# A change to a kernel

A Trainium2 kernel in raw Bass. Each change is traced through the code before it is run; then its result is given, and at the end why.

## The inputs

From the reference program:

~~~python
kernel_name = 'mk_prb_d1_jaxref_r4_37ef63'
_drawn_inputs = setup_inputs
def setup_inputs(seed: int=0):
    np.random.seed(seed)
    _w = jnp.asarray
    def _L0_attn_setup():
        import jax, jax.numpy as jnp
        import numpy as np
        B, S, E, H = (4, 1024, 256, 16)
        D = E // H
        def _xavier(key, out_f, in_f):
            lim = float(np.sqrt(6.0 / (in_f + out_f)))
            return jax.random.uniform(key, (out_f, in_f), jnp.float32, -lim, lim)
        def _feature_map(t):
            return jax.nn.elu(t) + 1.0
        key = jax.random.key(seed)
        ks = jax.random.split(key, 9)
        x = jax.random.normal(ks[0], (B, S, E), jnp.float32)
        Wq = _xavier(ks[1], E, E)
        Wk = _xavier(ks[2], E, E)
        Wv = _xavier(ks[3], E, E)
        Wo = _xavier(ks[4], E, E)
        bq = jnp.zeros((E,), jnp.float32)
        bk = jnp.zeros((E,), jnp.float32)
        bv = jnp.zeros((E,), jnp.float32)
        bo = jnp.zeros((E,), jnp.float32)
        return {'x': x, 'Wq': Wq, 'bq': bq, 'Wk': Wk, 'bk': bk, 'Wv': Wv, 'bv': bv, 'Wo': Wo, 'bo': bo}
    _L0_attn_in = _L0_attn_setup()
    def _L0_ffn_setup():
        import jax, jax.numpy as jnp
        import numpy as np
        N, T, D = (4, 1024, 256)
        NUM_EXPERTS = 8
        EXPERT_CAP = 2.0
        MLP_RATIO = 4
        HIDDEN = MLP_RATIO * D
        key = jax.random.key(seed)
        k1, k2, k3, k4 = jax.random.split(key, 4)
        x = jax.random.normal(k1, (N, T, D), dtype=jnp.float32)
        gate_w = jax.random.truncated_normal(k2, -2.0, 2.0, (D, NUM_EXPERTS), dtype=jnp.float32) * 0.02
        w1 = jax.random.normal(k3, (NUM_EXPERTS, D, HIDDEN), dtype=jnp.float32) * 0.02
        w2 = jax.random.normal(k4, (NUM_EXPERTS, HIDDEN, D), dtype=jnp.float32) * 0.02
        return {'x': x, 'gate_w': gate_w, 'w1': w1, 'w2': w2}
    _L0_ffn_in = _L0_ffn_setup()
    _d = {'L0_attn_x': _L0_attn_in['x'], 'L0_attn_Wq': _L0_attn_in['Wq'], 'L0_attn_bq': _L0_attn_in['bq'], 'L0_attn_Wk': _L0_attn_in['Wk'], 'L0_attn_bk': _L0_attn_in['bk'], 'L0_attn_Wv': _L0_attn_in['Wv'], 'L0_attn_bv': _L0_attn_in['bv'], 'L0_attn_Wo': _L0_attn_in['Wo'], 'L0_attn_bo': _L0_attn_in['bo'], 'L0_ffn_gate_w': _L0_ffn_in['gate_w'], 'L0_ffn_w1': _L0_ffn_in['w1'], 'L0_ffn_w2': _L0_ffn_in['w2']}
    _x0 = _d['L0_attn_x']
    _d['L0_attn_x'] = jax.random.normal(jax.random.fold_in(jax.random.key(seed), 1), (16, 1024, 256), dtype=_x0.dtype)
    del _x0
    return _d
def setup_inputs(seed=0):
    import zlib
    import numpy as np
    out = dict(_drawn_inputs(seed))
    spreads = {'L0_attn_bq': (0.0, 0.8),
     'L0_attn_bk': (0.0, 0.8),
     'L0_attn_bv': (0.0, 0.1),
     'L0_attn_bo': (0.0, 0.1)}
    factors = {'L0_attn_Wq': 7.54, 'L0_attn_Wk': 4.179}
    for name, (base, spread) in spreads.items():
        noise = np.random.default_rng([zlib.crc32(name.encode()), seed]).standard_normal(out[name].shape)
        drawn = base * np.exp(spread * noise) if base else spread * noise
        out[name] = jnp.asarray(drawn.astype(out[name].dtype))
    for name, factor in factors.items():
        out[name] = (out[name] * factor).astype(out[name].dtype)
    return out
~~~

## The kernel

This version passes the check below. Parts that the changes do not touch are left out, as marked.

~~~python
from contextlib import ExitStack
import concourse.bass as bass
from concourse import mybir
ALU = mybir.AluOpType
ACT = mybir.ActivationFunctionType
F32 = mybir.dt.float32
F16 = mybir.dt.float16
BF16 = mybir.dt.bfloat16
U32 = mybir.dt.uint32
I32 = mybir.dt.int32
AX = mybir.AxisListType
ds = bass.ds
P = 128
S = 1024
D = 256
E = 8
HID = 1024
CAP = 2 * S // E
HD = 16
NT = S // P
DC = D // P
HC = HID // P
HALF = NT // 2
XSCALE = 2.0 ** 11
EXP_MASK = 0x7F800000
TOP = 8
class Counts:
    def __init__(self):
        self.of = {}
    def add(self, sem, per, step, credit):
        self.of[sem.name] = (per, step, credit)
        return sem
    def at(self, sem, n, k=0):
        per, step, credit = self.of[sem.name]
        return n * (per * step) + (k + 1 + credit) * step
    def credit(self, sem):
        per, step, credit = self.of[sem.name]
        return credit * step
def held(eng, value):
    return value if isinstance(value, int) else eng.to_reg(value)
def block_program(nc, x, Wq, bq, Wk, bk, Wv, bv, Wo, bo, gate_w, w1, w2, out, table, mix, acc):
# ... lines 42 to 44 left out
    XR = 3
# ... lines 46 to 53 left out
    HEADS = D // HD
    QUAD = 32
    x_rows = x.rearrange("n (j p) d -> n p j d", p=P)
# ... lines 57 to 70 left out
    with ExitStack() as whole:
# ... lines 72 to 74 left out
        at, credit = counts.at, counts.credit
        def event(name, per=1, step=1, credit=0):
            return counts.add(sem(name), per, step, credit)
        def sb_in(ctx):
            return lambda name, shape, dt: ctx.enter_context(nc.sbuf_tensor(name, shape, dt))
# ... lines 80 to 86 stand in the diff
        scales = sb("scales", [P, E, 5], F32)
        consts = event("consts")
# ... lines 89 to 94 left out
        anti = sb("anti", [P, P], F32)
# ... lines 96 to 137 left out
        def weight_high(act, load, r, i):
            act.wait_ge(part_in[r], at(part_in[r], load))
            act.wait_ge(cur_done, at(cur_done, load))
            nc.scalar.activation(part_dst(i, 0, r), staged(r), ACT.Copy,
                                 scale=cur[i][:, 2 + r // 2:3 + r // 2]).then_inc(whi_done, 1)
# ... lines 143 to 243 left out
        with ExitStack() as ctx:
            sb, ps = sb_in(ctx), ps_in(ctx)
            xring = sb("xring", [P, XR, NT, D], F32)
            x2ring = sb("x2ring", [P, 2, NT, D], F32)
# ... lines 248 to 256 left out
            minus_half = sb("minus_half", [P, NT], F32)
            xm = sb("xm", [P, HALF, D], F32)
# ... lines 259 to 265 stand in the diff
            wq = sb("wq", [P, 2, DC, D], F16)
            wkv = sb("wkv", [P, 2, DC, 2 * D], F16)
            wg = sb("wg", [P, 2, DC, E], F16)
            woT = sb("woT", [P, DC, D], F32)
            bqT = sb("bqT", [P, DC], F32)
# ... lines 271 to 277 stand in the diff
            winv = sb("winv", [P, 3], F32)
            winv_neg = sb("winv_neg", [P, 3], F32)
            head_mask = sb("head_mask", [P, P], F32)
            ek = sb("ek", [P, 2, D], F32)
            phik = sb("phik", [P, 4, D], F32)
            kv1 = sb("kv1", [P, 4, 2 * DC, P + 1], F32)
            eps = sb("eps", [P, 1], F32)
            bqT_neg = sb("bqT_neg", [P, DC], F32)
            bqT_one = sb("bqT_one", [P, DC], F32)
# ... lines 287 to 295 left out
            ksz = sb("ksz", [P, DC, HEADS + QUAD], F32)
            spread = sb("spread", [P, NT, DC, P], BF16)
# ... lines 298 to 300 left out
            bias_hi = qz[0][:, 0, 0:D].bitcast(F16)
# ... lines 302 to 312 left out
            rowno = sb("rowno", [P, 1], I32)
            rowbit = sb("rowbit", [P, 3, 2], I32)
            rowpart = sb("rowpart", [P, 2, 3], F32)
            pE = ps("pE", [P, 512])
            pP = [ps(f"pP{i}", [P, 512]) for i in range(2)]
            pG = ps("pG", [P, 2, HALF, 64])
            pKV = ps("pKV", [P, 512])
            pQ = ps("pQ", [P, 512])
            pD = ps("pD", [P, 512])
            pO = ps("pO", [P, 512])
            banks_z = {True: [pE, pD, pE, pD], False: [pD, pKV, pD, pKV]}
            banks_o = {True: [pO, pE, pO, pD], False: [pO, pG, pO, pG]}
            banks_mo, banks_kv = {True: pD, False: pP[0]}, {True: pD, False: pP[1]}
# ... lines 326 to 333 stand in the diff
            x2_in = event("x2_in", step=16)
            zero_out = event("zero_out", step=16)
# ... lines 336 to 380 left out
            piece_in = [event(f"piece_in{i}", per=PIECES // 2, step=16) for i in range(2)]
# ... lines 382 to 384 left out
            off_step = event("off_step")
# ... lines 386 to 414 stand in the diff
                        piece = n * (PIECES // 2) + q // 2
                        value = held(sp, at(piece_done[i], n, q // 2 - 1))
                        sp.wait_ge(consts, 1)
                        sp.wait_ge(piece_done[i], value)
                        if i == 0:
                            dst, src = wpiece[:, 0, :], w1_rows[ds(piece * P, P), :]
                        else:
                            dst = wpiece[:, 1, :].rearrange("p (r d) -> p r d", r=4)
                            src = w2_rows[ds(piece * (4 * P), 4 * P), :].rearrange("(r p) d -> p r d", p=P)
                        sp.dma_start(dst, src).then_inc(piece_in[i], 16)
# ... lines 425 to 456 left out
                def body(n, s1, s2, load, load2, scan, nxt):
# ... lines 458 to 492 left out
                    if s1:
                        sp.dma_start(
                            acc_rows[ds(n, 1)].rearrange("o p j d -> p (o j) d"),
                            zeros[:, :].unsqueeze(1).to_broadcast([P, NT, D])).then_inc(zero_out, 16)
# ... lines 497 to 502 left out
                    if s2:
# ... lines 504 to 509 stand in the diff
                        (NB - 2, NB - 1, True, True, False, True, False), (NB - 1, NB, True, True, False, True, False),
                        (NB, NB + LAG - 1, False, True, False, True, False),
                        (NB + LAG - 1, NB + LAG, False, True, False, False, False)]:
                    if hi - lo == 1:
                        if lo == NB - 2:
# ... lines 515 to 528 left out
                for h in range(2):
# ... lines 530 to 532 left out
                    value = held(sp, at(mix_out[h], NB - 1))
                    sp.wait_ge(consts, 1)
                    sp.wait_ge(mix_out[h], value)
# ... lines 536 to 571 stand in the diff
                    pool.wait_ge(aggr_done, value)
                    g.tensor_scalar(veps[:, :], moments[:, :, 1], 1e-5, None, ALU.add).then_inc(veps_done, 1)
                    pool.wait_ge(veps_done, at(veps_done, n))
                    pool.wait_ge(rstd_done, at(rstd_done, n, -1))
                    g.tensor_tensor(rpow[:, :], veps[:, :], minus_half[:, :], ALU.pow).then_inc(rpow_done, 1)
                def centre(n, j):
# ... lines 578 to 580 left out
                        pool.wait_ge(lo_done, at(lo_done, n, j - HALF))
                    g.tensor_scalar(xm[:, j % HALF, :], xring[:, n % XR, j, :], moments[:, j, 0:1], None, ALU.subtract).then_inc(xm_done, 1)
# ... lines 583 to 592 stand in the diff
                    pool.wait_ge(kv_turned, at(kv_turned, m, -1))
                    g.tensor_copy(kvs[:, :, :], kvring[:, ds(m % QR, 1), :, :].rearrange("p o c t -> p (o c) t")).then_inc(kvs_done, 1)
                    value = held(pool, at(kvs_done, m))
                    pool.wait_ge(consts, 1)
                    pool.wait_ge(kvs_done, value)
                    for c in range(DC):
                        g.tensor_tensor(kvm[:, c, :], kvs[:, c, 0:P], head_mask[:, :], ALU.mult).then_inc(kvm_done, 1)
                        first = HEADS + c * (P // HD)
                        g.tensor_scalar(ksz[:, c, first:first + P // HD], head_mask[:, :].rearrange("p (b i) -> p b i", i=HD)[:, :, 0],
                                        kvs[:, c, P:P + 1], None, ALU.mult).then_inc(kvm_done, 1)
                def add_bo(m, u):
                    pool.wait_ge(x2_in, at(x2_in, m))
                    tiles = x2ring[:, ds(m % 2, 1), 2 * u:2 * u + 2, :].rearrange("p o j d -> p (o j) d")
                    g.tensor_tensor(tiles, tiles, bo_all[:, :].unsqueeze(1).to_broadcast([P, 2, D]), ALU.add).then_inc(bo_done, 1)
                for n in range(NB):
# ... lines 608 to 612 left out
                    if n < NB - 1:
# ... lines 614 to 619 stand in the diff
                        pool.wait_ge(sc_step, at(sc_step, 0, 0))
                        g.partition_all_reduce(ewall[:, :, :].rearrange("p a e -> p (a e)"),
                                               ewmax[:, :, :].rearrange("p a e -> p (a e)"), P,
                                               bass.bass_isa.ReduceOp.max).then_inc(sc_fold, 1)
# ... lines 624 to 632 left out
                    add_bo(NB - 1, u)
# ... lines 634 to 647 stand in the diff
                    if jj == 0:
# ... lines 649 to 651 left out
                    a.activation(xhl[h][:, jj, 0, :, :].rearrange("p c t -> p (c t)"), xm[:, j % HALF, :], ACT.Copy,
                                            scale=rstd[:, j:j + 1]).then_inc(hi_done, 1)
                def keys(n, j):
                    act.wait_ge(proj, at(proj, n, j))
                    act.wait_ge(k_done, at(k_done, n, j - 2))
                    a.activation(ek[:, j % 2, :], pP[j % 2][:, 0:D], ACT.Relu, scale=winv_neg[:, 2:3]).then_inc(kneg_done, 1)
                    act.wait_ge(kv_used, at(kv_used, n, j - 4))
                    a.activation(kv1[:, j % 4, :, 0:P], pP[j % 2][:, :].rearrange("p (c t) -> p c t", c=2 * DC),
                                 ACT.Copy, scale=winv[:, 2:3]).then_inc(kv_done, 1)
                    act.wait_ge(kneg_done, at(kneg_done, n, j))
                    a.activation(ek[:, j % 2, :], ek[:, j % 2, :], ACT.Exp, scale=-1.0).then_inc(ek_done, 1)
                def queries(n, u):
# ... lines 664 to 666 left out
                    a.activation(eq[:, u % 2, :], pQ[:, :], ACT.Relu, scale=winv_neg[:, 0:1], bias=bqT_neg[:, c:c + 1]).then_inc(qneg_done, 1)
                    a.activation(qraw[:, u % 2, :], pQ[:, :], ACT.Identity, scale=winv[:, 0:1], bias=bqT_one[:, c:c + 1]).then_inc(qraw_done, 1)
                    act.wait_ge(qneg_done, at(qneg_done, n, u))
                    a.activation(eq[:, u % 2, :], eq[:, u % 2, :], ACT.Exp, scale=-1.0).then_inc(eq_done, 1)
                def gate_exp(n, h):
                    act.wait_ge(gsub_done, at(gsub_done, n, h))
                    a.activation(gexp[:, h, :, :], gsub[:, h, :, :], ACT.Exp, scale=winv[:, 1:2]).then_inc(gexp_done, 1)
                def sums_out(n):
                    act.wait_ge(kv_used, at(kv_used, n, NT - 1))
                    a.activation(kvring[:, n % QR, :, :].rearrange("p c t -> p (c t)"), pKV[:, 0:DC * (P + 1)], ACT.Copy).then_inc(kv_out, 1)
                def shift(m):
                    act.wait_ge(den, at(den, m))
                    a.activation(dd[:, :], pE[:, 0:P], ACT.Identity, bias=eps[:, 0:1]).then_inc(shifted, 1)
                def blocks_out(m, alone=False):
                    act.wait_ge(kv_turned, at(kv_turned, m))
                    a.activation(kvT[:, :, :].rearrange("p c t -> p (c t)"), banks_kv[not alone][:, 0:DC * P], ACT.Copy).then_inc(kvT_done, 1)
# ... lines 683 to 692 stand in the diff
                        if j < HALF:
# ... lines 694 to 730 left out
            def _(dve):
# ... lines 732 to 734 left out
                def stats_of(n, j):
                    if j == 0:
                        dve.wait_ge(x_in, at(x_in, n))
                    last = v.bn_stats(stats[:, j, :], tile_of(n, j))
                    if j == NT - 1:
                        last.then_inc(stat_done, 1)
                def moments_of(n):
                    value = held(dve, at(veps_done, n, -1))
                    dve.wait_ge(consts, 1)
                    dve.wait_ge(veps_done, value)
                    if not (isinstance(n, int) and n == 0):
                        value = held(dve, at(xm_done, n, -1))
                        dve.wait_ge(consts, 1)
                        dve.wait_ge(xm_done, value)
                    value = held(dve, at(stat_done, n))
                    dve.wait_ge(consts, 1)
                    dve.wait_ge(stat_done, value)
# ... lines 752 to 805 stand in the diff
                    dve.wait_ge(rpow_done, at(rpow_done, n))
                    v.tensor_scalar(rstd[:, :], rpow[:, :], XSCALE, None, ALU.mult).then_inc(rstd_done, 1)
                def low(n, j):
                    h, jj = divmod(j, HALF)
                    if j == 0:
                        dve.wait_ge(rstd_done, at(rstd_done, n))
                    dve.wait_ge(hi_done, at(hi_done, n, j))
                    v.scalar_tensor_tensor(
                        out=xhl[h][:, jj, 1, :, :].rearrange("p c t -> p (c t)"), in0=xm[:, j % HALF, :],
                        scalar=rstd[:, j:j + 1], in1=xhl[h][:, jj, 0, :, :].rearrange("p c t -> p (c t)"),
                        op0=ALU.mult, op1=ALU.subtract).then_inc(lo_done, 1)
                def gate_max(n, h):
                    dve.wait_ge(gated, at(gated, n, h))
                    v.tensor_reduce(gmax[:, h, :], pG[:, h, :, 0:E], AX.X, ALU.max).then_inc(gmax_done, 1)
                    dve.wait_ge(gmax_done, at(gmax_done, n, h))
                    v.tensor_tensor(gsub[:, h, :, :], pG[:, h, :, 0:E],
                                                 gmax[:, h, :].unsqueeze(2).to_broadcast([P, HALF, E]), ALU.subtract).then_inc(gsub_done, 1)
                def gate_probs(n, h):
                    dve.wait_ge(gexp_done, at(gexp_done, n, h))
                    v.tensor_reduce(gsum[:, h, :], gexp[:, h, :, :], AX.X, ALU.add).then_inc(gsum_done, 1)
# ... lines 826 to 850 left out
                def split_rest(m):
# ... lines 852 to 856 left out
                    v.tensor_tensor(zpart[:, 2, :], zrest[:, :], zpart[:, 1, :], ALU.subtract).then_inc(zsplit, 1)
                def divide(m, u, alone=False):
# ... lines 859 to 861 left out
                    v.tensor_tensor(qz[h][:, c, :], q, banks_z[not alone][u][:, :], ALU.mult).then_inc(qz_done, 1)
                def add_x(m, u, alone=False):
# ... lines 864 to 866 left out
                    v.tensor_tensor(tiles, tiles, pair(banks_o[not alone][u]), ALU.add).then_inc(mix_done, 1)
                def piece(n, q):
                    i = q % 2
                    dve.wait_ge(piece_in[i], at(piece_in[i], n, q // 2))
                    v.tensor_reduce(piece_max[:, i, ds(n * (PIECES // 2) + q // 2, 1)], wpiece[:, i, :],
                                                     AX.X, ALU.max, apply_absolute_value=True).then_inc(piece_done[i], 1)
                def turned_probs():
                    lanes = slice(0, 2 * rows_of(0))
# ... lines 875 to 880 stand in the diff
                        last = v.tensor_scalar(rowbit[:, k, 1:2], rowno[:, :], rows_of(k), None, ALU.bitwise_and)
                    last.then_inc(off_step, 1)
                    dve.wait_ge(off_step, at(off_step, 0))
                    for k in range(3):
                        v.tensor_scalar(rowpart[:, 0, k:k + 1], rowbit[:, k, 0:1], float(S // E), float(INST[k][0] * S), ALU.mult, ALU.add)
# ... lines 886 to 888 left out
                    v.tensor_tensor(rowoff[:, :], rowpart[:, 0, :], rowpart[:, 1, :], ALU.add).then_inc(off_step, 1)
                def fold_scales():
                    for i in range(2):
                        dve.wait_ge(piece_done[i], at(piece_done[i], PIECE_NB - 1, PIECES // 2 - 1))
                    v.tensor_reduce(ewmax[:, :, :], piece_max[:, :, :].rearrange("p a (e h) -> p a e h", h=2),
                                    AX.X, ALU.max).then_inc(sc_step, 1)
                def weight_scales():
# ... lines 896 to 900 left out
                    bits = ewpow[:, :, :].bitcast(U32)
                    v.tensor_scalar(bits, bits, EXP_MASK, None, ALU.bitwise_and).then_inc(sc_step, 1)
                    dve.wait_ge(sc_step, at(sc_step, 0, 3))
                    v.reciprocal(ewrec[:, :, :].rearrange("p a e -> p (a e)"), ewpow[:, :, :].rearrange("p a e -> p (a e)")).then_inc(sc_step, 1)
                    dve.wait_ge(sc_step, at(sc_step, 0, 4))
                    v.tensor_scalar(scales[:, :, 0], ewpow[:, 0, :], 2.0 ** -14 / XSCALE, None, ALU.mult)
                    v.tensor_scalar(scales[:, :, 1], ewrec[:, 0, :], 2.0 ** 6, None, ALU.mult)
                    v.tensor_scalar(scales[:, :, 2], ewrec[:, 0, :], 2.0 ** 14, None, ALU.mult)
                    v.tensor_scalar(scales[:, :, 3], ewrec[:, 1, :], 2.0 ** 14, None, ALU.mult)
                    v.scalar_tensor_tensor(out=scales[:, :, 4], in0=ewpow[:, 0, :], scalar=2.0 ** -20,
                                           in1=ewpow[:, 1, :], op0=ALU.mult, op1=ALU.mult).then_inc(sc_step, 1)
# ... lines 912 to 920 stand in the diff
                        if s2 and j == 1:
# ... lines 922 to 1004 left out
                    add_x(m + 1, u, True)
# ... lines 1006 to 1018 stand in the diff
                    pe.wait_ge(kv_done, at(kv_done, n, j - 2))
                    cols = slice(jj * P, (jj + 1) * P)
                    t.matmul(pP[j % 2][:, :], bias_lhs[:, :], bias_rows[:, :], start=True, stop=False)
                    terms = [(0, 0), (0, 1), (1, 0)]
                    for k, (a, b) in enumerate(terms):
                        for c in range(DC):
                            last = t.matmul(pP[j % 2][:, :], xT[h][:, a, c, cols], wkv[:, b, c, :], start=False,
                                            stop=k == 2 and c == DC - 1)
                    last.then_inc(proj, 1)
                def gate(n, j):
# ... lines 1029 to 1034 stand in the diff
                        for c in range(DC):
                            last = t.matmul(pG[:, h, jj, 0:E], xT[h][:, a, c, cols], wg[:, b, c, :],
# ... lines 1037 to 1039 left out
                def sum_kv(n, j):
                    pe.wait_ge(k_done, at(k_done, n, j))
# ... lines 1042 to 1047 stand in the diff
                                        skip_group_check=True)
                    last.then_inc(kv_used, 1)
                def q_part(n, u):
                    h, c = divmod(u, DC)
                    if c == 0:
# ... lines 1053 to 1058 stand in the diff
                            last = t.matmul(pQ[:, :], wq[:, b, cc, c * P:(c + 1) * P], xT[h][:, a, cc, :],
# ... lines 1060 to 1101 left out
                def turn_kv(m, alone=False):
                    if not alone:
                        pe.wait_ge(mix_done, at(mix_done, m, -1))
                    for c in range(DC):
                        last = t.transpose(banks_kv[not alone][:, c * P:(c + 1) * P], kvm[:, c, :], ident[:, :])
                    last.then_inc(kv_turned, 1)
                def fold_o(m, alone=False):
                    pe.wait_ge(kvT_done, at(kvT_done, m))
# ... lines 1110 to 1117 stand in the diff
                        project(n, j)
# ... lines 1119 to 1513 left out
~~~

## The check

Each version is built for the chip and then run in the instruction-level simulator with its race detector on. The run must end, and the outputs must be finite and agree with the reference within bounds. A version can fail by a data race, a semaphore race, a deadlock, NaN or inf, wrong values, a read of memory that it has not written, or a refusal by the build. The simulator fills memory that was never written with NaN and refuses most reads of bytes that still belong to an earlier tile.

## Change 1, to the kernel above

~~~diff
--- before.py
+++ after.py
@@ -80,7 +80,6 @@
         def ps_in(ctx):
             return lambda name, shape, dt=F32: ctx.enter_context(nc.psum_tensor(name, shape, dt))
         sb = sb_in(whole)
-        ident16 = sb("ident16", [P, P], F16)
         ident = sb("ident", [P, P], F32)
         picks = sb("picks", [P, NG * E * 2 * 4], U32)
         gains = sb("gains", [P, NG * E * 2 * 4], F32)
@@ -259,7 +258,6 @@
             wraw = xring[:, XR - 1, :, :].rearrange("p (w c) d -> p w c d", c=DC)
             graw = sb("graw", [P, DC, E], F32)
             bias_raw = x2ring[:, 1, 0:2, :].rearrange("p j d -> p (j d)")
-            bias_tmp = x2ring[:, 1, 2:4, :].rearrange("p j d -> p (j d)")
             bias_rows = sb("bias_rows", [P, 2 * D], F16)
             bias_lhs = sb("bias_lhs", [P, P], F16)
             row01 = sb("row01", [P, 1], F32)
@@ -271,7 +269,9 @@
             bo_row = sb("bo_row", [1, D], F32)
             bo_all = sb("bo_all", [P, D], F32)
             wmax = sb("wmax", [P, 5], F32)
-            wmax_all = sb("wmax_all", [P, 5], F32)
+            wmax_row = sb("wmax_row", [5, 1], F32)
+            wmax_diag = sb("wmax_diag", [5, 5], F32)
+            wsc_low = sb("wsc_low", [P, 1], F32)
             wpow = sb("wpow", [P, 3], F32)
             wsc = sb("wsc", [P, 3], F32)
             wrec = sb("wrec", [P, 3], F32)
@@ -326,8 +326,14 @@
             def pair(bank):
                 return (bank[:, :, :, :].rearrange("p a b c -> p (a b c)") if bank is pG else bank[:, :]).rearrange("p (i d) -> p i d", i=2)
             w_in = event("w_in", step=16)
-            wprep = event("wprep")
+            b_in = event("b_in", step=16)
+            wmaxed = event("wmaxed")
             wfold = event("wfold")
+            wdiag = event("wdiag")
+            wscaled = event("wscaled")
+            bias_step = event("bias_step")
+            lhs_done = event("lhs_done")
+            wlow = event("wlow")
             wturn = event("wturn")
             whi = event("whi")
             x_in = event("x_in", step=16)
@@ -386,29 +392,24 @@
             block = ctx.enter_context(nc.Block())
             @block.sync
             def _(sp):
-                for i, w in enumerate((Wq, Wk, Wv, Wo)):
+                sp.dma_start(xring[:, 0, :, :], x_rows[0]).then_inc(x_in, 16)
+                for i, w in ((1, Wk), (2, Wv), (0, Wq), (3, Wo)):
                     sp.dma_start(wraw[:, i, :, :], w.rearrange("(c p) d -> p c d", p=P)).then_inc(w_in, 16)
                 sp.dma_start(graw[:, :, :], gate_w.rearrange("(c p) e -> p c e", p=P)).then_inc(w_in, 16)
                 value = held(sp, at(consts, 0, 0))
                 sp.wait_ge(consts, 1)
                 sp.wait_ge(consts, value)
                 for r in range(2):
-                    sp.dma_start(bias_raw[r:r + 1, 0:D], bk.rearrange("(a n) -> a n", a=1)).then_inc(w_in, 16)
-                    sp.dma_start(bias_raw[r:r + 1, D:2 * D], bv.rearrange("(a n) -> a n", a=1)).then_inc(w_in, 16)
-                sp.dma_start(bo_row[:, :], bo.rearrange("(a n) -> a n", a=1)).then_inc(w_in, 16)
+                    sp.dma_start(bias_raw[r:r + 1, 0:D], bk.rearrange("(a n) -> a n", a=1)).then_inc(b_in, 16)
+                    sp.dma_start(bias_raw[r:r + 1, D:2 * D], bv.rearrange("(a n) -> a n", a=1)).then_inc(b_in, 16)
+                sp.dma_start(bo_row[:, :], bo.rearrange("(a n) -> a n", a=1)).then_inc(b_in, 16)
                 for c in range(DC):
-                    sp.dma_start(bqT[:, c:c + 1], bq[c * P:(c + 1) * P].rearrange("(p a) -> p a", a=1)).then_inc(w_in, 16)
-                sp.dma_start(xring[:, 0, :, :], x_rows[0]).then_inc(x_in, 16)
+                    sp.dma_start(bqT[:, c:c + 1], bq[c * P:(c + 1) * P].rearrange("(p a) -> p a", a=1)).then_inc(b_in, 16)
                 value = held(sp, at(x_in, 0))
                 sp.wait_ge(consts, 1)
                 sp.wait_ge(x_in, value)
                 sp.dma_start(xring[:, 1, :, :], x_rows[1]).then_inc(x_in, 16)
                 sp.dma_start(x2ring[:, 0, :, :], x_rows[0]).then_inc(x2_in, 16)
-                value = held(sp, at(consts, 0, 1))
-                sp.wait_ge(consts, 1)
-                sp.wait_ge(consts, value)
-                sp.wait_ge(wprep, at(wprep, 0, 18))
-                sp.wait_ge(wturn, at(wturn, 0, 3))
                 def pieces(n, which):
                     for q in which:
                         i = q % 2
@@ -504,6 +505,11 @@
                         store_mix(m, 1)
                 for j in range(HALF):
                     turn(0, j)
+                value = held(sp, at(consts, 0, 6))
+                sp.wait_ge(consts, 1)
+                sp.wait_ge(consts, value)
+                sp.wait_ge(bias_step, at(bias_step, 0, 2))
+                sp.wait_ge(wturn, at(wturn, 0, 3))
                 for lo, hi, s1, s2, load, load2, scan in [
                         (0, LAG, True, False, True, False, True), (LAG, PIECE_NB, True, True, True, True, True),
                         (PIECE_NB, NB - 2, True, True, True, True, False),
@@ -536,36 +542,36 @@
             @block.gpsimd
             def _(pool):
                 g = nc.gpsimd
+                g.memset(bias_raw[:, :], 0.0).then_inc(consts, 1)
+                g.memset(ident[:, :], 0.0).then_inc(consts, 1)
+                g.memset(wmax[:, :], 0.0).then_inc(consts, 1)
+                pool.wait_ge(consts, at(consts, 0, 1))
+                g.affine_select(out=ident[:, :], in_=ident[:, :], compare_op=ALU.not_equal, fill=1.0,
+                                base=0, pattern=[[-1, P]], channel_multiplier=1).then_inc(consts, 1)
+                g.memset(kv1[:, :, :, :], 1.0).then_inc(consts, 1)
                 for ev in (*row_out, *mix_out, *piece_done, xm_done, veps_done, rstd_done, *x_turned, kv_done, k_done, kv_used,
                            kv_out, gsub_done, q_proj, qraw_done, q_done, shifted, den, kv_turned, qz_done, mix_done,
                            gel_done, hlo_done, y_mm, y_done, wlo_done, *fin_out):
                     pool.sem_inc(ev, credit(ev))
-                g.memset(bias_raw[:, :], 0.0).then_inc(consts, 1)
+                g.memset(minus_half[:, :], -0.5).then_inc(consts, 1)
                 g.memset(zeros[:, :], 0.0).then_inc(consts, 1)
-                g.memset(ident[:, :], 0.0).then_inc(consts, 1)
-                g.memset(ident16[:, :], 0.0).then_inc(consts, 1)
-                g.memset(head_mask[:, :], 1.0).then_inc(consts, 1)
-                g.memset(minus_half[:, :], -0.5).then_inc(consts, 1)
-                g.iota(rowno[:, :], pattern=[[0, 1]], base=0, channel_multiplier=1).then_inc(consts, 1)
-                g.memset(kv1[:, :, :, :], 1.0).then_inc(consts, 1)
-                g.memset(ksz[:, :, :], 0.0)
-                g.memset(anti[:, :], 0.0)
-                g.memset(wmax[:, :], 0.0).then_inc(consts, 1)
-                pool.wait_ge(consts, at(consts, 0, 8))
-                for m in (ident, ident16):
-                    g.affine_select(out=m[:, :], in_=m[:, :], compare_op=ALU.not_equal, fill=1.0,
-                                              base=0, pattern=[[-1, P]], channel_multiplier=1).then_inc(consts, 1)
-                blocks = head_mask[:, :].rearrange("p (b i) -> p b i", i=HD)
-                g.affine_select(out=blocks, in_=blocks, compare_op=ALU.is_ge, fill=0.0,
-                                          base=0, pattern=[[-HD, P // HD], [0, HD]], channel_multiplier=1).then_inc(consts, 1)
-                pool.wait_ge(consts, at(consts, 0, 11))
-                g.affine_select(out=blocks, in_=blocks, compare_op=ALU.is_ge, fill=0.0,
-                                          base=HD - 1, pattern=[[HD, P // HD], [0, HD]], channel_multiplier=-1).then_inc(consts, 1)
-                pool.wait_ge(consts, at(consts, 0, 12))
-                pool.wait_ge(w_in, at(w_in, 0, 11))
-                g.partition_broadcast(bo_all[:, :], bo_row[:, :], P).then_inc(consts, 1)
-                pool.wait_ge(wprep, at(wprep, 0, 2))
-                g.partition_all_reduce(wmax_all[:, :], wmax[:, :], P, bass.bass_isa.ReduceOp.max).then_inc(wfold, 1)
+                def later_consts():
+                    blocks = head_mask[:, :].rearrange("p (b i) -> p b i", i=HD)
+                    g.memset(ksz[:, :, :], 0.0)
+                    g.memset(anti[:, :], 0.0)
+                    g.memset(head_mask[:, :], 1.0).then_inc(consts, 1)
+                    g.iota(rowno[:, :], pattern=[[0, 1]], base=0, channel_multiplier=1).then_inc(consts, 1)
+                    pool.wait_ge(consts, at(consts, 0, 7))
+                    g.affine_select(out=blocks, in_=blocks, compare_op=ALU.is_ge, fill=0.0,
+                                    base=0, pattern=[[-HD, P // HD], [0, HD]], channel_multiplier=1).then_inc(consts, 1)
+                    pool.wait_ge(consts, at(consts, 0, 9))
+                    g.affine_select(out=blocks, in_=blocks, compare_op=ALU.is_ge, fill=0.0,
+                                    base=HD - 1, pattern=[[HD, P // HD], [0, HD]], channel_multiplier=-1).then_inc(consts, 1)
+                    g.tensor_copy(spread[:, :, :, :].rearrange("p j c (b i) -> p (j c b) i", i=HD),
+                                  ident[:, :].unsqueeze(2).to_broadcast([P, P, HD])).then_inc(consts, 1)
+                    g.affine_select(out=anti[:, :], in_=anti[:, :], compare_op=ALU.not_equal, fill=1.0,
+                                    base=1 - P, pattern=[[1, P]], channel_multiplier=1).then_inc(consts, 1)
+                    pool.wait_ge(consts, at(consts, 0, 12))
                 def norm(n):
                     value = held(pool, at(aggr_done, n))
                     pool.wait_ge(consts, 1)
@@ -583,10 +589,6 @@
                 norm(0)
                 for j in range(HALF):
                     centre(0, j)
-                g.tensor_copy(spread[:, :, :, :].rearrange("p j c (b i) -> p (j c b) i", i=HD),
-                              ident[:, :].unsqueeze(2).to_broadcast([P, P, HD])).then_inc(consts, 1)
-                g.affine_select(out=anti[:, :], in_=anti[:, :], compare_op=ALU.not_equal, fill=1.0,
-                                base=1 - P, pattern=[[1, P]], channel_multiplier=1).then_inc(consts, 1)
                 def blocks_of(m):
                     pool.wait_ge(kv_out, at(kv_out, m))
                     pool.wait_ge(den, at(den, m, -1))
@@ -614,6 +616,8 @@
                         norm(n + 1)
                         for j in range(HALF):
                             centre(n + 1, j)
+                    if n == 0:
+                        later_consts()
                     if n + 1 >= LAG:
                         blocks_of(n + 1 - LAG)
                     if n == PIECE_NB:
@@ -634,14 +638,17 @@
             @block.scalar
             def _(act):
                 a = nc.scalar
-                act.wait_ge(wprep, at(wprep, 0, 8))
-                for i, (src, dst) in enumerate(((pP[0], wq[:, 0, :, :]), (pP[1], wkv[:, 0, :, 0:D]), (pQ, wkv[:, 0, :, D:2 * D]))):
-                    act.wait_ge(wturn, at(wturn, 0, i))
-                    a.activation(dst, src[:, :].rearrange("p (c e) -> p c e", c=DC), ACT.Copy,
-                                        scale=wsc[:, (0, 2, 2)[i]:(0, 2, 2)[i] + 1]).then_inc(whi, 1)
-                a.activation(wg[:, 0, :, :], graw[:, :, :], ACT.Copy, scale=wsc[:, 1:2]).then_inc(whi, 1)
-                act.wait_ge(wturn, at(wturn, 0, 3))
-                a.activation(woT[:, :, :], pD[:, :].rearrange("p (c e) -> p c e", c=DC), ACT.Copy).then_inc(whi, 1)
+                def weights_high():
+                    act.wait_ge(wscaled, at(wscaled, 0, 4))
+                    for i, (src, dst, col) in enumerate(((pP[1], wkv[:, 0, :, 0:D], 2), (pQ, wkv[:, 0, :, D:2 * D], 2),
+                                                         (pP[0], wq[:, 0, :, :], 0))):
+                        act.wait_ge(wturn, at(wturn, 0, i))
+                        a.activation(dst, src[:, :].rearrange("p (c e) -> p c e", c=DC), ACT.Copy, scale=wsc[:, col:col + 1]).then_inc(whi, 1)
+                    a.activation(wg[:, 0, :, :], graw[:, :, :], ACT.Copy, scale=wsc[:, 1:2]).then_inc(whi, 1)
+                    act.wait_ge(wturn, at(wturn, 0, 3))
+                    a.activation(woT[:, :, :], pD[:, :].rearrange("p (c e) -> p c e", c=DC), ACT.Copy).then_inc(whi, 1)
+                    act.wait_ge(wfold, at(wfold, 0, 2))
+                    a.activation(bo_all[:, :], pKV[:, 0:D], ACT.Copy).then_inc(whi, 1)
                 def high(n, j):
                     h, jj = divmod(j, HALF)
                     act.wait_ge(xm_done, at(xm_done, n, j))
@@ -683,10 +690,11 @@
                 def folded_out(m, alone=False):
                     act.wait_ge(mo_mm, at(mo_mm, m))
                     a.activation(mo[:, :, :].rearrange("p c d -> p (c d)"), banks_mo[not alone][:, :], ACT.Copy).then_inc(mo_done, 1)
-                act.wait_ge(consts, at(consts, 0, 9))
+                act.wait_ge(consts, at(consts, 0, 4))
                 act.wait_ge(rstd_done, at(rstd_done, 0))
                 for j in range(HALF):
                     high(0, j)
+                weights_high()
                 for n in range(NB):
                     m, s2, nxt = n - LAG, n >= LAG, n < NB - 1
                     for j in range(NT):
@@ -752,54 +760,57 @@
                     for j in range(NT):
                         last = v.bn_aggr(moments[:, j, :], stats[:, j, :])
                     last.then_inc(aggr_done, 1)
-                dve.wait_ge(w_in, at(w_in, 0, 11))
-                dve.wait_ge(consts, at(consts, 0, 12))
-                v.tensor_scalar(bqT_neg[:, :], bqT[:, :], -1.0, None, ALU.mult)
-                v.tensor_scalar(bqT_one[:, :], bqT[:, :], 1.0, None, ALU.add)
-                v.memset(eps[:, :], 1e-6)
-                for col, src in ((0, wraw[:, 0, :, :]), (2, wraw[:, 1, :, :]), (3, wraw[:, 2, :, :])):
-                    v.tensor_reduce(wmax[:, col:col + 1], src, AX.XY, ALU.max, apply_absolute_value=True)
-                v.tensor_reduce(wmax[:, 1:2], graw[:, :, :], AX.XY, ALU.max, apply_absolute_value=True).then_inc(wprep, 1)
-                v.tensor_reduce(wmax[:, 4:5], bias_raw[:, :], AX.X, ALU.max, apply_absolute_value=True).then_inc(wprep, 1)
-                v.tensor_tensor(row01[:, :], ident[:, 0:1], ident[:, 1:2], ALU.add).then_inc(wprep, 1)
-                v.memset(bias_lhs[:, :], XSCALE).then_inc(wprep, 1)
-                dve.wait_ge(wfold, at(wfold, 0))
-                v.tensor_copy(wpow[:, 0:2], wmax_all[:, 0:2])
-                v.tensor_reduce(wpow[:, 2:3], wmax_all[:, 2:5], AX.X, ALU.max).then_inc(wprep, 1)
-                dve.wait_ge(wprep, at(wprep, 0, 4))
-                v.tensor_scalar(wpow[:, :], wpow[:, :], 2.0 ** -60, None, ALU.max).then_inc(wprep, 1)
-                dve.wait_ge(wprep, at(wprep, 0, 5))
-                bits = wpow[:, :].bitcast(U32)
-                v.tensor_scalar(bits, bits, EXP_MASK, None, ALU.bitwise_and).then_inc(wprep, 1)
-                dve.wait_ge(wprep, at(wprep, 0, 6))
-                v.reciprocal(wrec[:, :], wpow[:, :]).then_inc(wprep, 1)
-                dve.wait_ge(wprep, at(wprep, 0, 7))
-                v.tensor_scalar(wsc[:, :], wrec[:, :], 2.0 ** 14, None, ALU.mult).then_inc(wprep, 1)
-                v.tensor_scalar(winv_neg[:, :], wpow[:, :], -2.0 ** -14 / XSCALE, None, ALU.mult)
-                v.tensor_scalar(winv[:, :], wpow[:, :], 2.0 ** -14 / XSCALE, None, ALU.mult).then_inc(wprep, 1)
-                dve.wait_ge(wprep, at(wprep, 0, 9))
-                for i, (src, s, hi, lo) in enumerate((
-                        (pP[0], 0, wq[:, 0, :, :], wq[:, 1, :, :]),
-                        (pP[1], 2, wkv[:, 0, :, 0:D], wkv[:, 1, :, 0:D]),
-                        (pQ, 2, wkv[:, 0, :, D:2 * D], wkv[:, 1, :, D:2 * D]),
-                        (None, 1, wg[:, 0, :, :], wg[:, 1, :, :]))):
+                def bias_factors():
+                    v.memset(bias_lhs[:, :], XSCALE).then_inc(lhs_done, 1)
+                    v.memset(eps[:, :], 1e-6)
+                    dve.wait_ge(consts, at(consts, 0, 3))
+                    v.tensor_tensor(row01[:, :], ident[:, 0:1], ident[:, 1:2], ALU.add).then_inc(lhs_done, 1)
+                    dve.wait_ge(lhs_done, at(lhs_done, 0, 1))
+                    v.tensor_scalar(bias_lhs[:, :], bias_lhs[:, :], row01[:, 0:1], None, ALU.mult).then_inc(lhs_done, 1)
+                def weight_maxima():
+                    dve.wait_ge(w_in, at(w_in, 0, 4))
+                    for col, src in ((2, wraw[:, 1, :, :]), (3, wraw[:, 2, :, :]), (0, wraw[:, 0, :, :])):
+                        v.tensor_reduce(wmax[:, col:col + 1], src, AX.XY, ALU.max, apply_absolute_value=True)
+                    v.tensor_reduce(wmax[:, 1:2], graw[:, :, :], AX.XY, ALU.max, apply_absolute_value=True)
+                    dve.wait_ge(b_in, at(b_in, 0, 6))
+                    v.tensor_reduce(wmax[:, 4:5], bias_raw[:, :], AX.X, ALU.max, apply_absolute_value=True).then_inc(wmaxed, 1)
+                    v.tensor_scalar(bqT_neg[:, :], bqT[:, :], -1.0, None, ALU.mult)
+                    v.tensor_scalar(bqT_one[:, :], bqT[:, :], 1.0, None, ALU.add)
+                def fold_maxima():
+                    dve.wait_ge(wfold, at(wfold, 0, 0))
+                    v.tensor_reduce(wmax_row[:, :], pE[0:5, 0:P], AX.X, ALU.max).then_inc(wdiag, 1)
+                    dve.wait_ge(wdiag, at(wdiag, 0, 0))
+                    v.tensor_scalar(wmax_diag[:, :], ident[0:5, 0:5], wmax_row[:, 0:1], None, ALU.mult).then_inc(wdiag, 1)
+                def weight_factors():
+                    dve.wait_ge(wfold, at(wfold, 0, 1))
+                    v.tensor_scalar(wpow[:, 0:2], pE[:, P:P + 2], 2.0 ** -60, None, ALU.max)
+                    v.tensor_reduce(wpow[:, 2:3], pE[:, P + 2:P + 5], AX.X, ALU.max).then_inc(wscaled, 1)
+                    dve.wait_ge(wscaled, at(wscaled, 0, 0))
+                    v.tensor_scalar(wpow[:, 2:3], wpow[:, 2:3], 2.0 ** -60, None, ALU.max).then_inc(wscaled, 1)
+                    dve.wait_ge(wscaled, at(wscaled, 0, 1))
+                    bits = wpow[:, :].bitcast(U32)
+                    v.tensor_scalar(bits, bits, EXP_MASK, None, ALU.bitwise_and).then_inc(wscaled, 1)
+                    dve.wait_ge(wscaled, at(wscaled, 0, 2))
+                    v.reciprocal(wrec[:, :], wpow[:, :]).then_inc(wscaled, 1)
+                    dve.wait_ge(wscaled, at(wscaled, 0, 3))
+                    v.tensor_scalar(wsc[:, :], wrec[:, :], 2.0 ** 14, None, ALU.mult).then_inc(wscaled, 1)
+                    dve.wait_ge(wscaled, at(wscaled, 0, 4))
+                    v.tensor_scalar(wsc_low[:, :], wsc[:, 2:3], ident[:, 1:2], None, ALU.mult).then_inc(bias_step, 1)
+                    v.tensor_scalar(winv_neg[:, :], wpow[:, :], -2.0 ** -14 / XSCALE, None, ALU.mult)
+                    v.tensor_scalar(winv[:, :], wpow[:, :], 2.0 ** -14 / XSCALE, None, ALU.mult).then_inc(wscaled, 1)
+                def bias_high():
+                    dve.wait_ge(bias_step, at(bias_step, 0, 0))
+                    v.tensor_scalar(bias_hi[:, :], bias_raw[:, :], wsc_low[:, 0:1], None, ALU.mult).then_inc(bias_step, 1)
+                def bias_both():
+                    dve.wait_ge(bias_step, at(bias_step, 0, 1))
+                    v.scalar_tensor_tensor(out=bias_rows[:, :], in0=bias_raw[:, :], scalar=wsc[:, 2:3],
+                                           in1=bias_hi[:, :], op0=ALU.mult, op1=ALU.subtract).then_inc(bias_step, 1)
+                def weight_rest(i):
+                    src, s, hi, lo = ((pP[1], 2, wkv[:, 0, :, 0:D], wkv[:, 1, :, 0:D]), (pQ, 2, wkv[:, 0, :, D:2 * D], wkv[:, 1, :, D:2 * D]),
+                                      (pP[0], 0, wq[:, 0, :, :], wq[:, 1, :, :]), (None, 1, wg[:, 0, :, :], wg[:, 1, :, :]))[i]
                     full = graw[:, :, :] if src is None else src[:, :].rearrange("p (c e) -> p c e", c=DC)
                     dve.wait_ge(whi, at(whi, 0, i))
-                    v.scalar_tensor_tensor(out=lo, in0=full, scalar=wsc[:, s:s + 1], in1=hi,
-                                                    op0=ALU.mult, op1=ALU.subtract).then_inc(wprep, 1)
-                for j in range(NT):
-                    stats_of(0, j)
-                moments_of(0)
-                v.tensor_scalar(bias_hi[:, :], bias_raw[:, :], wsc[:, 2:3], None, ALU.mult).then_inc(wprep, 1)
-                dve.wait_ge(wprep, at(wprep, 0, 14))
-                v.scalar_tensor_tensor(out=bias_tmp[:, :], in0=bias_raw[:, :], scalar=wsc[:, 2:3],
-                                                in1=bias_hi[:, :], op0=ALU.mult, op1=ALU.subtract).then_inc(wprep, 1)
-                dve.wait_ge(wprep, at(wprep, 0, 15))
-                v.tensor_scalar(bias_tmp[:, :], bias_tmp[:, :], ident[:, 1:2], None, ALU.mult).then_inc(wprep, 1)
-                dve.wait_ge(wprep, at(wprep, 0, 16))
-                v.scalar_tensor_tensor(out=bias_rows[:, :], in0=bias_hi[:, :], scalar=ident[:, 0:1],
-                                                in1=bias_tmp[:, :], op0=ALU.mult, op1=ALU.add).then_inc(wprep, 1)
-                v.tensor_scalar(bias_lhs[:, :], bias_lhs[:, :], row01[:, 0:1], None, ALU.mult).then_inc(wprep, 1)
+                    v.scalar_tensor_tensor(out=lo, in0=full, scalar=wsc[:, s:s + 1], in1=hi, op0=ALU.mult, op1=ALU.subtract).then_inc(wlow, 1)
                 def root_of(n):
                     if not (isinstance(n, int) and n == 0):
                         dve.wait_ge(lo_done, at(lo_done, n, -1))
@@ -875,6 +886,7 @@
                     dve.wait_ge(p_turned, at(p_turned, 0))
                     v.tensor_copy(rows[lanes, :], pQ[lanes, :]).then_inc(rows_done, 1)
                 def offsets():
+                    dve.wait_ge(consts, at(consts, 0, 8))
                     for k in range(3):
                         b_bits = (rows_of(k) // E - 1) * E
                         v.tensor_scalar(rowbit[:, k, 0:1], rowno[:, :], b_bits, None, ALU.bitwise_and)
@@ -912,9 +924,24 @@
                 def top_slot(n, j):
                     if PREP < n < NB:
                         top_part(dve, 0, n - PREP - 1, j)
+                bias_factors()
+                for j in range(NT):
+                    stats_of(0, j)
+                moments_of(0)
+                weight_maxima()
                 root_of(0)
-                for j in range(HALF):
-                    low(0, j)
+                fold_maxima()
+                low(0, 0)
+                low(0, 1)
+                weight_factors()
+                bias_high()
+                weight_rest(0)
+                weight_rest(1)
+                bias_both()
+                low(0, 2)
+                low(0, 3)
+                weight_rest(3)
+                weight_rest(2)
                 def body(n, s2, nxt):
                     m = n - LAG
                     for j in range(NT):
@@ -1006,13 +1033,20 @@
             @block.tensor
             def _(pe):
                 t = nc.tensor
-                pe.wait_ge(consts, at(consts, 0, 12))
-                pe.wait_ge(w_in, at(w_in, 0, 11))
-                for i, dst in enumerate((pP[0], pP[1], pQ, pD)):
+                pe.wait_ge(consts, at(consts, 0, 4))
+                pe.wait_ge(w_in, at(w_in, 0, 4))
+                for i, dst in ((1, pP[1]), (2, pQ), (0, pP[0]), (3, pD)):
                     for c in range(DC):
                         for r in range(DC):
                             last = t.transpose(dst[:, c * D + r * P:c * D + (r + 1) * P], wraw[:, i, r, c * P:(c + 1) * P], ident[:, :])
                     last.then_inc(wturn, 1)
+                ones = kv1[:, 0, 0, 0:P]
+                pe.wait_ge(wmaxed, at(wmaxed, 0))
+                t.transpose(pE[0:5, 0:P], wmax[:, :], ident[:, :]).then_inc(wfold, 1)
+                pe.wait_ge(wdiag, at(wdiag, 0, 1))
+                t.matmul(pE[:, P:P + 5], ones[0:5, :], wmax_diag[:, :], start=True, stop=True).then_inc(wfold, 1)
+                pe.wait_ge(b_in, at(b_in, 0, 6))
+                t.matmul(pKV[:, 0:D], ones[0:1, :], bo_row[:, :], start=True, stop=True).then_inc(wfold, 1)
                 def project(n, j):
                     h, jj = divmod(j, HALF)
                     pe.wait_ge(x_turned[j], at(x_turned[j], n))
@@ -1029,6 +1063,8 @@
                     h, jj = divmod(j, HALF)
                     cols = slice(jj * P, (jj + 1) * P)
                     terms = [(0, 0), (0, 1), (1, 0)]
+                    if n == 0 and j == 0:
+                        pe.wait_ge(wlow, at(wlow, 0, 2))
                     if jj == 0:
                         pe.wait_ge(gsub_done, at(gsub_done, n, h - 1))
                     for k, (a, b) in enumerate(terms):
@@ -1042,6 +1078,8 @@
                     pe.wait_ge(kv_done, at(kv_done, n, j))
                     if j == 0:
                         pe.wait_ge(kv_out, at(kv_out, n, -1))
+                    if n == 0 and j == 0:
+                        pe.wait_ge(whi, at(whi, 0, 5))
                     for c in range(DC):
                         last = t.matmul(pKV[:, c * (P + 1):(c + 1) * (P + 1)], phik[:, j % 4, c * P:(c + 1) * P],
                                         kv1[:, j % 4, DC + c, :], start=j == 0 and c == 0, stop=j == NT - 1,
@@ -1053,6 +1091,8 @@
                         for j in range(h * HALF, (h + 1) * HALF):
                             pe.wait_ge(x_turned[j], at(x_turned[j], n))
                     pe.wait_ge(qraw_done, at(qraw_done, n, u - 1))
+                    if n == 0 and u == 0:
+                        pe.wait_ge(wlow, at(wlow, 0, 3))
                     terms = [(0, 0), (0, 1), (1, 0)]
                     for k, (a, b) in enumerate(terms):
                         for cc in range(DC):
@@ -1110,8 +1150,9 @@
                     for c in range(DC):
                         last = t.matmul(banks_mo[not alone][:, c * D:(c + 1) * D], kvT[:, c, :], woT[:, c, :], start=True, stop=True)
                     last.then_inc(mo_mm, 1)
-                pe.wait_ge(wprep, at(wprep, 0, 18))
-                pe.wait_ge(whi, at(whi, 0, 4))
+                pe.wait_ge(lhs_done, at(lhs_done, 0, 2))
+                pe.wait_ge(bias_step, at(bias_step, 0, 2))
+                pe.wait_ge(wlow, at(wlow, 0, 1))
                 def body(n, s2):
                     m = n - LAG
                     for j in range(NT):
~~~

### Trace

1. Hunks in order.
- Top: `ident16` goes.
- Buffers: `bias_tmp` and `wmax_all` go. `wmax_row` [5,1], `wmax_diag` [5,5] and `wsc_low` [P,1] come.
- Events: `wprep` is split into `b_in`, `wmaxed`, `wdiag`, `wscaled`, `bias_step`, `lhs_done` and `wlow`.
- Sync: x into `xring` slot 0 goes first. Weights load as Wk, Wv, Wq, Wo. Biases count on `b_in`. The waits for `consts`, the bias steps and `wturn` move behind `turn(0, j)`.
- GpSimd: constants are reordered and `later_consts` is new. `bo_all` and the maximum fold leave this engine.
- Scalar: `weights_high` runs after `high(0, 0..3)`. It reads pP[1], pQ, pP[0], `graw`, pD and pKV.
- Vector: setup becomes functions, called in a new order. `offsets` gains a `consts` wait.
- Tensor: transposes fill pP[1], pQ, pP[0], pD. Then come pE[0:5, 0:P], pE[:, P:P+5] and pKV[:, 0:D]. `gate`, `sum_kv` and `q_part` gain first-trip waits. The prelude waits shrink to `lhs_done`, `bias_step` and `wlow`.

2. `consts` counts: bias_raw 1, ident 2, wmax 3, ident select 4, kv1 5, minus_half 6, zeros 7, head_mask 8, iota 9, block selects 10 and 11, spread 12, anti 13. `at(consts, 0, 1)` is 2, so ident is cleared before its select. Index 3 is 4, so the vector read of ident in `row01` is covered, and so is the wmax memset. Index 4 is 5, which covers kv1 for `ones`. Indices 6 (zeros), 7 (head_mask) and 8 (iota) give 7, 8 and 9, and index 12 gives 13. All are reachable.

3. Does `rpow` read `minus_half` before its memset is done? The memset precedes `veps` on the same queue, and `pool.wait_ge(veps_done, at(veps_done, n))` waits for that later instruction. The Trainium skill's GPSIMD reference warns only about partitions that a different core wrote; here both instructions use matching partitions. The question closes there.

4. The credits now come after the instructions that raise `consts` to 5. Can a credited semaphore be raised by another engine first? Vector passes `veps_done` at its credit, then `root_of(0)` needs `rpow_done`, issued after all credits. Scalar starts with `rstd_done`, which follows that. Tensor's setup raises only `wturn` and `wfold`, which carry no credit. No mix-up appears in the printed lines.

5. DMA counts: `w_in` gets 4 + 1 = 5 DMAs, and index 4 is 80, the full count. `b_in` gets 2·2 + 1 + 2 = 7, and index 6 is 112, the full count. `bias_raw` is cleared before its rows load, because Sync waits for `consts` 1.

6. Maximum fold: wmax [P,5] is transposed to pE[0:5, 0:P], and `wmax_row` is its row maximum. The diagonal times `ones[0:5, :]` (K = 5) puts the five maxima on all 128 partitions at pE[:, P:P+5]. Vector's read of the transpose ends before the matmul, by `wdiag` 2. Columns 0, 1 and 2..4 match `wpow`. All operands start at partition 0, the output is fp32, and each matmul stays within one bank.

7. Bias rows: `wsc_low` is nonzero on partition 1 only, so `bias_hi` is zero on row 0 and the rounded value on row 1. `bias_rows` becomes rounded high on row 0 and the remainder on row 1. Other rows of `bias_raw` are 0. This is the value the old code formed. `bias_step` counts 1, 2, 3, and index 2 is 3.

8. `ones` lives in kv1 slot 0, which `keys(0, 0)` overwrites on Scalar. `weights_high` ends with `act.wait_ge(wfold, at(wfold, 0, 2))`, value 3, so both matmuls that read `ones` are done by then. pKV is read by Scalar into `bo_all` at `whi` 6, and `sum_kv` waits for index 5 = 6 before its first write. Both close.

9. Reuse of xring slot 2 and x2ring slot 1: Sync waits for `bias_step` 3 and `wturn` 4 before the body loop. Vector's maxima precede `bias_step` on its queue, so those reads are ended too.

10. Order of low parts: the calls are `weight_rest(0)`, `(1)`, `(3)`, `(2)`, giving `wlow` 1 (Wk, pP[1]), 2 (Wv, pQ), 3 (gate), 4 (Wq, pP[0]). `gate` waits for 3 and `q_part` for 4, so the operands are ready there. The waits on `whi` are 1, 2, 4, 3, matching Scalar's order pP[1], pQ, pP[0], gate.

11. Who protects the source banks against their next writers? pQ is next written by `q_part`, after `wlow` 4, so its reader (count 2) is done. pP[1] is next written by `project(0, 1)`, after `wlow` 2, also done. pP[0] is next written by `project(0, 0)`: `t.matmul(pP[j % 2][:, :], bias_lhs[:, :], bias_rows[:, :], start=True, stop=False)` with j = 0. That is the first call in the tensor body; no `gate` or `q_part` precedes it.

12. Waits before that matmul: `lhs_done` 3, `bias_step` 3, `wlow` at index 1 = 2, then `x_turned[0]` and `kv_done` at `(0, -2)`, which is a credit value. `wlow` 2 says that `weight_rest(1)` ended. `bias_step` 3 says that `bias_both` ended. Both come before `weight_rest(2)` in Vector's order: bias_both, low(0,2), low(0,3), rest(3), rest(2). The reader `in0=full` over pP[0] belongs to `wlow` 4, which is not waited for.

13. Can `x_turned[0]` supply the order? The body of `turn` is left out. It moves the product of `low(0, 0)`, which precedes `weight_factors`. Even a wait on all four first-half lows would end at `low(0, 3)`, still ahead of `weight_rest(2)`. In the old code the wait for `wprep` index 18 covered every low part and `whi` index 4 every Scalar read; both are removed.

14. Scalar's side: its read of pP[0] gives `whi` 3. Tensor knows only `whi` 2, through `weight_rest(1)`. So that read is unordered against `project(0, 0)` as well. Vector still has two `low` calls and the gate remainder to do before reading pP[0], while Tensor may start its matmul once `bias_step` is 3. An overwrite before the read would spoil the low part of Wq, and an overlap is a bank collision: the Trainium skill's PSUM page says two engines in one bank and quadrant at once raise an error.

15. Remaining places: `later_consts` ends with `consts` 13 before `blocks_of`, so spread and head_mask are ready there. `offsets` waits for 9, the iota. Setup shows no cycle: Tensor's folds need Vector's `wmaxed` and `wdiag`, which come before Vector's waits on `wfold` 2 and `whi`. Whether omitted lines name `ident16` cannot be seen.

16. Weighing: setup values and counts hold and no deadlock shows. The one fault is pP[0], rewritten by `project(0, 0)` with nothing ordering it after Vector's `weight_rest(2)` read or Scalar's third copy. With the race detector on, the forecast is a data race on that bank, met before any wrong output is compared.

Verdict before the run: it fails with a data race (chance of passing: 6 in 100).

### Result

The version failed with a data race.

~~~text
PsumBankConflict: PSUM bank conflict (core 0): PE WRITE(pP0) and the earlier Activation READ(pP0) both use PSUM bank 1, partitions 0-31, and nothing orders them: the earlier instruction is Activation instruction #7 and engine PE is only synchronized with Activation instructions through #6.
Prior Instruction I-1564 : ACT Activation wait:S[wturn]>=3 out=[dt.float16@wq_set:[[1024, 128], [1, 512]]] in=[dt.float32@pP0_set:[[512, 128], [1, 512]], 0, dt.float32@wsc_set:[[3, 128], [1, 1]], 0] func=ActivationFunctionType.Copy  update:S[whi]++1
Current Instruction I-6026 :  PE Matmult wait:S[kv_done]>=1 out=[dt.float32@pP0_set:[[512, 128], [1, 512]]] in=[dt.float16@bias_rows_set:[[512, 128], [1, 512]], dt.float16@bias_lhs_set:[[128, 128], [1, 128]]] start_tensor_calc=True stop_tensor_calc=False tile_size=(128, 128) tile_position=(0, 0) 
~~~

## Trying a fix

Steps 11 to 14 found this fault. The message's PE WRITE(pP0) is I-6026, the bias matmul of `project(0, 0)`; Activation instruction #7, I-1564, is the third copy in `weights_high`. PE is ordered only through #6, the second copy. A repair can order PE after `whi` 3 and `wlow` 4; index 3 supplies both.

~~~diff
--- before.py
+++ after.py
@@ -1153,5 +1153,5 @@
                 pe.wait_ge(lhs_done, at(lhs_done, 0, 2))
                 pe.wait_ge(bias_step, at(bias_step, 0, 2))
-                pe.wait_ge(wlow, at(wlow, 0, 1))
+                pe.wait_ge(wlow, at(wlow, 0, 3))
                 def body(n, s2):
                     m = n - LAG
~~~

`wlow` 4 follows Vector's last read of pP[0], and that read follows `whi` 3, so both readers are ordered before the bank's next write. Exactly four increments exist. Their printed prerequisites need only setup work that PE has already issued, so no cycle shows. The later `wlow` waits become redundant but harmless. The remaining risk is a hidden second fault, such as left-out uses of `bo_all`, which Scalar now writes while `add_bo` has no direct wait for it. Chance of passing: 85 in 100.

The patched version passed the check.

The run confirms that `wlow` 4 before the body closes the conflict and brings no deadlock; the patched version was not run on a chip. The patch cures the fault. It gives up the overlap of the first `project` calls with Vector's last two lows and the gate and Wq remainders. The waits in `gate` and `q_part` could now go. The pass found no fault in the left-out uses of `bo_all`, named only as a risk.

## Why change 1 failed

The deciding rule is in the message and the Trainium skill's PSUM page: accesses by two engines to one bank and quadrant must be ordered. In the passing kernel `pe.wait_ge(wprep, at(wprep, 0, 18))` and `pe.wait_ge(whi, at(whi, 0, 4))` covered both reads. A chip may be harmed: an overlap raises `PSUM_COLLISION` and an early overwrite spoils the scaled copy of Wq in `wq`.

The trace in hindsight. Steps 11 to 14 decided it, and step 14 found the pair that the message names. Two incidental slips. Step 1 lists `b_in` among the parts of `wprep`, but `b_in` takes the bias DMAs off `w_in`; step 5 counts both correctly. Step 4 says "Scalar starts with `rstd_done`", but `act.wait_ge(consts, at(consts, 0, 4))`, value 5, comes first; its conclusion stands. The recount of index 18 in step 13 holds: low parts are indices 10 to 13, `bias_lhs` is 18. Step 11's "first call in the tensor body" rests on printed lines, since `project(n, j)` directly follows `for j in range(NT):`. Only the call of the body with n = 0 is left out, and the message shows a matmul from `bias_rows` into pP0 behind `kv_done` 1. Step 13 leaned on an unseen `turn`; the result settles that it brings no order past Activation #6. The patched version passed with the other setup steps as the change left them, so the run disputes none of them.

To carry over. When a broad setup wait is split into several counts, list every reader of each PSUM bank used as setup scratch and check that the first later writer of that bank is ordered after every one of them, especially where the reordered reads now come after the count it waits for.
